# Re-ordering of the start-up phase across all engines of the fused attention and MoE kernel: first-chunk statistics, decay table, weight cast, routing and first scores

A Trainium2 kernel in raw Bass, reviewed for correctness before it was run.

## The reference

~~~python
import numpy as np
import jax
import jax.numpy as jnp
def _softmax(x, axis=-1):
    return jax.nn.softmax(x, axis=axis)
def _gelu(x):
    return jax.nn.gelu(x, approximate=True)
def _silu(x):
    return jax.nn.silu(x)
def _sigmoid(x):
    return jax.nn.sigmoid(x)
def _layernorm(x, axis=-1, eps=1e-05):
    m = jnp.mean(x, axis=axis, keepdims=True)
    v = jnp.var(x, axis=axis, keepdims=True)
    return (x - m) / jnp.sqrt(v + eps)
def _scatter_add(tgt, idx, src, axis=0):
    return tgt.at[idx].add(src)
def _segment_sum(src, seg, n):
    return jax.ops.segment_sum(src, seg, n)
kernel_name = 'mk_prb_d1_jaxref_r8_69f707'
def setup_inputs(seed: int=0):
    np.random.seed(seed)
    _w = jnp.asarray
    def _L0_attn_setup():
        import jax, jax.numpy as jnp
        import numpy as np
        B, S, D = (8, 256, 128)
        EPS = 1e-07
        def _loc_weights(steps):
            idx = jnp.arange(steps)
            location = jnp.abs(idx[None, :] - idx[:, None]).astype(jnp.float32)
            lw = 1.0 / (location + EPS) * (location != 0).astype(jnp.float32)
            return lw
        key = jax.random.key(seed)
        kx, kw = jax.random.split(key)
        x = jax.random.normal(kx, (B, S, D), dtype=jnp.float32)
        limit = float(np.sqrt(6.0 / (D + D)))
        W = jax.random.uniform(kw, (D, D), dtype=jnp.float32, minval=-limit, maxval=limit)
        b = jnp.zeros((D,), dtype=jnp.float32)
        return {'x': x, 'W': W, 'b': b}
    _L0_attn_in = _L0_attn_setup()
    def _L0_ffn_setup():
        import jax, jax.numpy as jnp
        import numpy as np
        BS, SLEN, DIM = (1, 256, 128)
        NUM_EXPERTS, TOP_K = (8, 2)
        HID = 176
        def _masked_grouped_mm(x, w, onehot):
            g = jnp.einsum('tk,gnk->tgn', x, w, preferred_element_type=jnp.float32)
            return jnp.einsum('tgn,tg->tn', g, onehot)
        def moe_forward(x, gate_w, expert_bias, w_up, w_down, shared_w_up, shared_w_down):
            bs, slen, dim = x.shape
            xf = x.reshape(-1, dim)
            scores = jax.nn.sigmoid((xf @ gate_w.T).astype(jnp.float32))
            biased = scores + expert_bias
            _, sel = jax.lax.top_k(biased, TOP_K)
            top_scores = jnp.take_along_axis(scores, sel, axis=-1)
            flat_sel = sel.reshape(-1)
            counts = jnp.bincount(flat_sel, length=NUM_EXPERTS)
            order = jnp.argsort(flat_sel, stable=True)
            scores_sorted = top_scores.reshape(-1)[order]
            token_ids = order // TOP_K
            routed_in = (xf[token_ids] * scores_sorted[:, None]).astype(x.dtype)
            seg = jnp.repeat(jnp.arange(NUM_EXPERTS), counts, total_repeat_length=flat_sel.shape[0])
            onehot = jax.nn.one_hot(seg, NUM_EXPERTS, dtype=jnp.float32)
            h = _masked_grouped_mm(routed_in.astype(jnp.bfloat16), w_up.astype(jnp.bfloat16), onehot)
            h = jnp.square(jax.nn.relu(h.astype(jnp.bfloat16)))
            routed_out = _masked_grouped_mm(h.astype(jnp.bfloat16), w_down.astype(jnp.bfloat16), onehot)
            routed_out = routed_out.astype(jnp.bfloat16).astype(x.dtype)
            hs = jnp.square(jax.nn.relu(xf @ shared_w_up.T))
            shared_out = hs @ shared_w_down.T
            combined = jnp.zeros((flat_sel.shape[0], dim), routed_out.dtype).at[order].set(routed_out)
            out = combined.reshape(-1, TOP_K, dim).sum(axis=1) + shared_out
            return out.reshape(bs, slen, dim)
        key = jax.random.key(seed)
        k = jax.random.split(key, 6)
        s = 0.02
        return {'x': jax.random.normal(k[0], (BS, SLEN, DIM), jnp.float32), 'gate_w': jax.random.normal(k[1], (NUM_EXPERTS, DIM), jnp.float32) * s, 'expert_bias': jnp.zeros((NUM_EXPERTS,), jnp.float32), 'w_up': jax.random.normal(k[2], (NUM_EXPERTS, HID, DIM), jnp.float32) * s, 'w_down': jax.random.normal(k[3], (NUM_EXPERTS, DIM, HID), jnp.float32) * s, 'shared_w_up': jax.random.normal(k[4], (HID, DIM), jnp.float32) * s, 'shared_w_down': jax.random.normal(k[5], (DIM, HID), jnp.float32) * s}
    _L0_ffn_in = _L0_ffn_setup()
    _d = {'L0_attn_x': _L0_attn_in['x'], 'L0_attn_W': _L0_attn_in['W'], 'L0_attn_b': _L0_attn_in['b'], 'L0_ffn_gate_w': _L0_ffn_in['gate_w'], 'L0_ffn_expert_bias': _L0_ffn_in['expert_bias'], 'L0_ffn_w_up': _L0_ffn_in['w_up'], 'L0_ffn_w_down': _L0_ffn_in['w_down'], 'L0_ffn_shared_w_up': _L0_ffn_in['shared_w_up'], 'L0_ffn_shared_w_down': _L0_ffn_in['shared_w_down']}
    _x0 = _d['L0_attn_x']
    _d['L0_attn_x'] = jax.random.normal(jax.random.fold_in(jax.random.key(seed), 1), (16, 256, 128), dtype=_x0.dtype)
    del _x0
    return _d
def reference(L0_attn_x, L0_attn_W, L0_attn_b, L0_ffn_gate_w, L0_ffn_expert_bias, L0_ffn_w_up, L0_ffn_w_down, L0_ffn_shared_w_up, L0_ffn_shared_w_down):
    def _L0_attn_ref(x, W, b):
        import jax, jax.numpy as jnp
        import numpy as np
        B, S, D = (8, 256, 128)
        EPS = 1e-07
        def _loc_weights(steps):
            idx = jnp.arange(steps)
            location = jnp.abs(idx[None, :] - idx[:, None]).astype(jnp.float32)
            lw = 1.0 / (location + EPS) * (location != 0).astype(jnp.float32)
            return lw
        steps = x.shape[1]
        x_tran = jnp.matmul(x, W) + b
        weights = jnp.einsum('bsd,btd->bst', x_tran, x)
        lw = _loc_weights(steps)
        weights = jnp.exp(jnp.tanh(weights * lw))
        off_diag = 1.0 - jnp.eye(steps, dtype=weights.dtype)
        weights = weights * off_diag
        weights = weights / (jnp.sum(weights, axis=-1, keepdims=True) + EPS)
        return jnp.matmul(weights, x)
    def _L0_ffn_ref(x, gate_w, expert_bias, w_up, w_down, shared_w_up, shared_w_down):
        import jax, jax.numpy as jnp
        import numpy as np
        BS, SLEN, DIM = (1, 256, 128)
        NUM_EXPERTS, TOP_K = (8, 2)
        HID = 176
        def _masked_grouped_mm(x, w, onehot):
            g = jnp.einsum('tk,gnk->tgn', x, w, preferred_element_type=jnp.float32)
            return jnp.einsum('tgn,tg->tn', g, onehot)
        def moe_forward(x, gate_w, expert_bias, w_up, w_down, shared_w_up, shared_w_down):
            bs, slen, dim = x.shape
            xf = x.reshape(-1, dim)
            scores = jax.nn.sigmoid((xf @ gate_w.T).astype(jnp.float32))
            biased = scores + expert_bias
            _, sel = jax.lax.top_k(biased, TOP_K)
            top_scores = jnp.take_along_axis(scores, sel, axis=-1)
            flat_sel = sel.reshape(-1)
            counts = jnp.bincount(flat_sel, length=NUM_EXPERTS)
            order = jnp.argsort(flat_sel, stable=True)
            scores_sorted = top_scores.reshape(-1)[order]
            token_ids = order // TOP_K
            routed_in = (xf[token_ids] * scores_sorted[:, None]).astype(x.dtype)
            seg = jnp.repeat(jnp.arange(NUM_EXPERTS), counts, total_repeat_length=flat_sel.shape[0])
            onehot = jax.nn.one_hot(seg, NUM_EXPERTS, dtype=jnp.float32)
            h = _masked_grouped_mm(routed_in.astype(jnp.bfloat16), w_up.astype(jnp.bfloat16), onehot)
            h = jnp.square(jax.nn.relu(h.astype(jnp.bfloat16)))
            routed_out = _masked_grouped_mm(h.astype(jnp.bfloat16), w_down.astype(jnp.bfloat16), onehot)
            routed_out = routed_out.astype(jnp.bfloat16).astype(x.dtype)
            hs = jnp.square(jax.nn.relu(xf @ shared_w_up.T))
            shared_out = hs @ shared_w_down.T
            combined = jnp.zeros((flat_sel.shape[0], dim), routed_out.dtype).at[order].set(routed_out)
            out = combined.reshape(-1, TOP_K, dim).sum(axis=1) + shared_out
            return out.reshape(bs, slen, dim)
        return moe_forward(x, gate_w, expert_bias, w_up, w_down, shared_w_up, shared_w_down)
    x = L0_attn_x
    xn = _layernorm(x, axis=-1)
    x = x + _L0_attn_ref(xn, L0_attn_W, L0_attn_b) + _L0_ffn_ref(xn, L0_ffn_gate_w, L0_ffn_expert_bias, L0_ffn_w_up, L0_ffn_w_down, L0_ffn_shared_w_up, L0_ffn_shared_w_down)
    return x
_drawn_inputs = setup_inputs
def setup_inputs(seed=0):
    import zlib
    import numpy as np
    out = dict(_drawn_inputs(seed))
    spreads = {'L0_attn_b': (0.0, 0.8), 'L0_ffn_expert_bias': (0.0, 0.8)}
    factors = {'L0_ffn_gate_w': 8.0,
     'L0_ffn_w_up': 8.0,
     'L0_ffn_w_down': 8.0,
     'L0_ffn_shared_w_up': 3.717,
     'L0_ffn_shared_w_down': 3.457}
    for name, (base, spread) in spreads.items():
        noise = np.random.default_rng([zlib.crc32(name.encode()), seed]).standard_normal(out[name].shape)
        drawn = base * np.exp(spread * noise) if base else spread * noise
        out[name] = jnp.asarray(drawn.astype(out[name].dtype))
    for name, factor in factors.items():
        out[name] = (out[name] * factor).astype(out[name].dtype)
    return out
~~~

## The kernel before

This version passed the check below.

Parts that the change does not touch are left out, as marked.

~~~python
from contextlib import ExitStack
import concourse.bass as bass
from concourse import mybir
ALU = mybir.AluOpType
ACT = mybir.ActivationFunctionType
F32 = mybir.dt.float32
BF16 = mybir.dt.bfloat16
I32 = mybir.dt.int32
U32 = mybir.dt.uint32
P = 128
D = 128
S = 256
E = 8
HID = 176
TAIL = HID - P
NH = E * HID
KT = NH // P
Q = 2
TILES = 4
CH = TILES * P
LN_EPS = 1e-5
ATT_EPS = 1e-7
W_AT, REST_AT, B_AT, EB_AT, EARLY = 0, D, D + 64, D + 65, D + 65 + E
SUP_AT, SDOWN_AT, STAIL_AT, LATE = 0, P, P + D, P + D + D
def moe_attention_kernel(nc, x, early, late, up, down, out):
    NCH = x.shape[0]
    with ExitStack() as ctx:
        def sb(name, shape, dt=F32):
            return ctx.enter_context(nc.sbuf_tensor(name, shape, dt))
        def ps(name, shape, dt=F32):
            return ctx.enter_context(nc.psum_tensor(name, shape, dt))
        def sem(name):
            return ctx.enter_context(nc.semaphore(name))
        early_sb = sb("early_sb", [P, EARLY])
        late_sb = sb("late_sb", [P, LATE])
        up_raw = sb("up_raw", [P, NH])
        down_raw = sb("down_raw", [P, KT, D])
        upT = sb("upT", [P, NH], BF16)
        downT = sb("downT", [P, KT, D], BF16)
        W_sb = early_sb[:, W_AT:W_AT + D]
        restT = early_sb[:, REST_AT:REST_AT + 64]
        b_sb = early_sb[:, B_AT:B_AT + 1]
        ebias = early_sb[:, EB_AT:EB_AT + E]
        supT = late_sb[:, SUP_AT:SUP_AT + P]
        sdown_main = late_sb[:, SDOWN_AT:SDOWN_AT + D]
        sdown_tail = late_sb[:, STAIL_AT:STAIL_AT + D]
        ident = sb("ident", [P, P])
        ident_b = sb("ident_b", [P, P], BF16)
        dist_i = sb("dist_i", [P, 2 * P], I32)
        dist = sb("dist", [P, 2 * P])
        inv_dist = sb("inv_dist", [P, 2 * P])
        decay = sb("decay", [P, 4 * P])
        minus_half = sb("minus_half", [P, TILES])
        eps = sb("eps", [P, 1])
        std = sb("std", [P, TILES])
        unused = sb("unused", [P, 1])
        x_sb = sb("x_sb", [P, NCH, TILES, D])
        stats = sb("stats", [P, TILES, 6])
        meanvar = sb("meanvar", [P, 2, TILES, 2])
        var_eps = sb("var_eps", [P, TILES])
        rstd = sb("rstd", [P, 2, TILES])
        xn = sb("xn", [P, NCH, TILES, D + 2])
        xnT = sb("xnT", [P, 4, CH])
        xnTb = sb("xnTb", [P, 4, CH], BF16)
        projT = sb("projT", [P, 2, CH])
        weighted = sb("weighted", [P, 2, Q, 2 * S])
        probs = sb("probs", [P, 2, Q, 2 * S])
        rowsum = sb("rowsum", [P, Q, 2])
        rownorm = sb("rownorm", [P, Q, 2])
        scaled = sb("scaled", [P, 2, 2, D])
        resid = sb("resid", [P, 2, TILES, D])
        final = sb("final", [P, NCH, TILES, D])
        gate_sign = sb("gate_sign", [P, 1])
        expneg = sb("expneg", [P, S])
        onep = sb("onep", [P, TILES, E])
        scores = sb("scores", [P, TILES, E])
# ... lines 77 to 93 left out
        out_ps = ps("out_ps", [P, 2 * CH])
        x_loaded = [sem(f"x_loaded{c}") for c in range(NCH)]
        x_first = [sem(f"x_first{h}") for h in range(2)]
        eps_set, std_made, first_rstd = sem("eps_set"), sem("std_made"), sem("first_rstd")
        decay_turned, decay_copied = sem("decay_turned"), sem("decay_copied")
        early_loaded, late_loaded = sem("early_loaded"), sem("late_loaded")
        up_loaded, down_loaded = sem("up_loaded"), sem("down_loaded")
        up_cast, down_cast = sem("up_cast"), sem("down_cast")
        ident_step, ident_made = sem("ident_step"), sem("ident_made")
        iotas_made, ones_set, halves_set = sem("iotas_made"), sem("ones_set"), sem("halves_set")
        fillers_set, decay_step, inverse_made, decay_made = (
            sem("fillers_set"), sem("decay_step"), sem("inverse_made"), sem("decay_made"))
        stats_step, stats_ready, rstd_step, rstd_ready, xn_ready = (
            sem("stats_step"), sem("stats_ready"), sem("rstd_step"), sem("rstd_ready"), sem("xn_ready"))
# ... lines 108 to 127 left out
        WARM = 12
        HALF = NH // 2
        PARTS = ((0, 4), (4, 8), (8, KT))
        K = 2
        MARK = 2.0 ** 127
# ... lines 133 to 141 left out
        LAST = NCH - 1
# ... lines 143 to 154 left out
        def hT_count(c):
            return 16 * (c // 2 + 1)
        block = ctx.enter_context(nc.Block())
        @block.sync
        def _(sp):
            def load_x(c):
                sp.dma_start(x_sb[:, c, :, :].rearrange("p t d -> p (t d)"), x[c, :, :]).then_inc(x_loaded[c], 16)
            def turn(c, t):
                sp.wait_ge(squared, TILES * c + t + 1)
                wait(sp, out_made, TILES * (c - 2) + t + 1)
                sp.dma_start_transpose(hiddenT[:, c % 2, t, :, :], hidden[:, t, :]).then_inc(hT_loaded[c % 2][t], 16)
            def store_last(h):
                sp.wait_ge(final_ready, 2 * LAST + h + 1)
                sp.dma_start(out[LAST, :, 2 * h * D:(2 * h + 2) * D],
                             final[:, LAST, 2 * h:2 * h + 2, :].rearrange("p t d -> p (t d)")).then_inc(stored, 16)
            def store(c):
                sp.wait_ge(final_ready, 2 * (c + 1))
                sp.dma_start(out[c, :, :], final[:, c, :, :].rearrange("p t d -> p (t d)")).then_inc(stored, 16)
            sp.dma_start(x_sb[:, 0, 0:2, :].rearrange("p t d -> p (t d)"), x[0, :, 0:2 * D]).then_inc(x_first[0], 16)
            load_x(1)
            sp.dma_start(late_sb[:, :], late).then_inc(late_loaded, 16)
            for c in range(2, NCH):
                load_x(c)
            for k in range(1, NCH):
                turn(k - 1, 0)
                turn(k - 1, 1)
                turn(k - 1, 2)
                if k >= 2:
                    store(k - 2)
                turn(k - 1, 3)
            for t in range(TILES - 1):
                turn(LAST, t)
            store(LAST - 1)
            store_last(0)
            store_last(1)
            sp.wait_ge(stored, 16 * (NCH + 1))
        @block.gpsimd
        def _(pool):
            g = nc.gpsimd
            g.iota(dist_i[:, 0:2 * P], pattern=[[1, 2 * P]], base=0, channel_multiplier=-1).then_inc(iotas_made, 1)
            g.memset(ident[:, :], 0.0).then_inc(ident_step, 1)
            pool.wait_ge(ident_step, 1)
            g.affine_select(out=ident[:, :], in_=ident[:, :], compare_op=ALU.not_equal, fill=1.0, base=0,
                            pattern=[[-1, P]], channel_multiplier=1).then_inc(ident_made, 1)
            g.memset(minus_half[:, :], -0.5).then_inc(halves_set, 1)
            def rsqrt(c):
                wait(pool, rstd_ready, c - 1)
                pool.wait_ge(stats_ready, c + 1)
# ... lines 203 to 208 left out
                g.tensor_tensor(rstd[:, c % 2, :], var_eps[:, :], minus_half[:, :], ALU.pow).then_inc(rstd_ready, 1)
            def normalize(c, at=0, to=TILES):
                pool.wait_ge(rstd_ready, c)
                for t in range(at, to):
                    g.tensor_scalar(xn[:, c, t, 0:D], x_sb[:, c, t, :], meanvar[:, c % 2, t, 0:1],
                                    rstd[:, c % 2, t:t + 1], ALU.subtract, ALU.mult).then_inc(xn_ready, 1)
# ... lines 215 to 220 left out
            def finish_decay():
                pool.wait_ge(inverse_made, 1)
                for at in (3, 0):
                    g.affine_select(out=decay[:, at * P:(at + 1) * P], in_=decay[:, 0:P],
                                    compare_op=ALU.not_equal, fill=0.0, base=0, pattern=[[-1, P]],
                                    channel_multiplier=1).then_inc(decay_made, 1)
            def narrow(c):
                pool.wait_ge(xT_taken, c + 1)
                wait(pool, h_made, TILES * (c - 3))
# ... lines 230 to 238 left out
                g.tensor_tensor(shidden[:, c % 2, :], srelu[:, c % 2, :], srelu[:, c % 2, :], ALU.mult
                                ).then_inc(sup_squared, 1)
            def add_x(c):
                pool.wait_ge(attn_scaled, c + 1)
                wait(pool, final_ready, 2 * (c - 1))
                g.tensor_tensor(resid[:, c % 2, 0:2, :], scaled[:, c % 2, :, :], x_sb[:, c, 0:2, :], ALU.add
                                ).then_inc(first_resid, 1)
            def square_rest(c):
                pool.wait_ge(rest_taken, c + 1)
                wait(pool, sdown_made, c - 3)
                g.tensor_tensor(rest_hidden[:, c % 4, :], rest_relu[:, c % 2, :], rest_relu[:, c % 2, :], ALU.mult
                                ).then_inc(rest_squared, 1)
            def narrow_ident():
                pool.wait_ge(ident_made, 1)
                g.tensor_copy(ident_b[:, :], ident[:, :]).then_inc(ident_narrowed, 1)
            def cast_down():
                pool.wait_ge(down_loaded, 16)
                g.tensor_copy(downT[:, :, :], down_raw[:, :, :]).then_inc(down_cast, 1)
            g.memset(xn[:, :, :, D:D + 2], 1.0).then_inc(ones_set, 1)
            finish_decay()
            rsqrt(1)
            narrow(0)
            normalize(1)
            mask(0, 0)
            square_rest(0)
            cast_down()
            rsqrt(2)
            narrow(1)
            normalize(2, 0, 2)
            mask(0, 1)
            normalize(2, 2, 4)
            make_gates(1)
            square_rest(1)
            square_shared(0)
            mask(1, 0)
            add_x(0)
            mask(1, 1)
            narrow_ident()
            narrow(2)
            for k in range(2, NCH + 1):
                f, c = k, k - 1
                if k + 1 < NCH:
                    rsqrt(k + 1)
                    normalize(k + 1)
                if f < NCH:
                    square_rest(f)
                add_x(c)
                square_shared(c)
                if f < NCH:
                    make_gates(f)
                    mask(f, 0)
                    mask(f, 1)
                if k + 1 < NCH:
                    narrow(k + 1)
        @block.scalar
        def _(act):
            a = nc.scalar
            act.dma_start(x_sb[:, 0, 2:4, :].rearrange("p t d -> p (t d)"), x[0, :, 2 * D:4 * D]).then_inc(x_first[1], 16)
            act.dma_start(early_sb[:, :], early).then_inc(early_loaded, 16)
            act.dma_start(up_raw[:, :], up).then_inc(up_loaded, 16)
            act.dma_start(down_raw[:, :, :].rearrange("p k d -> p (k d)"), down).then_inc(down_loaded, 16)
            def cast_up(half):
                act.wait_ge(up_loaded, 16)
                cols = slice(half * HALF, (half + 1) * HALF)
                a.activation(upT[:, cols], up_raw[:, cols], ACT.Copy).then_inc(up_cast, 1)
            def root():
                act.wait_ge(eps_set, 1)
                act.wait_ge(stats_ready, 1)
                a.activation(std[:, :], meanvar[:, 0, :, 1], ACT.Sqrt, bias=eps[:, :]).then_inc(std_made, 1)
                a.activation(unused[:, :], eps[:, :], ACT.Exp)
            def copy_decay():
                act.wait_ge(decay_turned, 1)
                a.activation(decay[:, 2 * P:3 * P], out_ps[:, 0:P], ACT.Copy).then_inc(decay_copied, 1)
            def take_xT(c):
                act.wait_ge(xT_made, c + 1)
                wait(act, sup_made, c - 3)
                wait(act, dots_made, Q * (c - 3))
                wait(act, xTb_ready, c - 3)
                a.activation(xnT[:, c % 4, :], small[:, :], ACT.Copy).then_inc(xT_taken, 1)
            def exp_logits(c):
                act.wait_ge(rest_made, c + 1)
                if c == 0:
                    act.wait_ge(sign_set, 2)
                wait(act, expT_made, c)
                a.activation(expneg[:, :], small[:, 0:S], ACT.Exp, scale=gate_sign[:, :]).then_inc(logits_taken, 1)
            def relu_rest(c):
                act.wait_ge(rest_made, c + 1)
                wait(act, rest_squared, c - 1)
                a.activation(rest_relu[:, c % 2, :], small[:, 0:S], ACT.Relu).then_inc(rest_taken, 1)
            def take_pair(c):
                act.wait_ge(top_found, c + 1)
                if c == 0:
                    act.wait_ge(fillers_set, 2)
                wait(act, marks_set, c)
                a.activation(pair[:, :, 0:2], top8[:, :, 0:2], ACT.Copy).then_inc(pair_set, 1)
            def take_proj(c):
                act.wait_ge(proj_made, c + 1)
                wait(act, dots_made, Q * (c - 1))
                a.activation(projT[:, c % 2, :], proj_bank(c)[:, :], ACT.Identity, bias=b_sb).then_inc(proj_taken, 1)
            def take_tanh(c, q):
                act.wait_ge(dots_taken, Q * c + q + 1)
                a.activation(weighted[:, c % 2, q, :], weighted[:, c % 2, q, :], ACT.Tanh).then_inc(tanh_done, 1)
            def take_exp(c, q):
                act.wait_ge(tanh_done, Q * c + q + 1)
                wait(act, attn_made, Q * (c - 2) + q + 1)
                a.activation(probs[:, c % 2, q, :], weighted[:, c % 2, q, :], ACT.Exp).then_inc(exp_done, 1)
            def relu_shared(c):
                act.wait_ge(sup_made, c + 1)
# ... lines 347 to 355 left out
            def square_last():
                t = TILES - 1
                act.wait_ge(hT_loaded[(LAST - 1) % 2][t], hT_count(LAST - 1))
                act.wait_ge(half_taken, 1)
                a.activation(hidden[:, t, 0:HALF], gated[:, t, 0:HALF], ACT.Square).then_inc(half_squared, 1)
                act.wait_ge(h_taken, TILES * NCH)
                a.activation(hidden[:, t, HALF:NH], gated[:, t, HALF:NH], ACT.Square).then_inc(squared, 1)
            def take_turned(part):
                at, to = PARTS[part]
                act.wait_ge(turned, part + 1)
                act.wait_ge(out_made, TILES * (LAST - 1))
                a.activation(hiddenT[:, LAST % 2, TILES - 1, at:to, :].rearrange("p j n -> p (j n)"),
                             turn_at(part)[:, 0:(to - at) * P], ACT.Copy).then_inc(turned_taken[part], 1)
            def square(c, t):
                act.wait_ge(h_taken, TILES * c + t + 1)
                if c >= 1:
                    act.wait_ge(hT_loaded[(c - 1) % 2][t], hT_count(c - 1))
                a.activation(hidden[:, t, :], gated[:, t, :], ACT.Square).then_inc(squared, 1)
            root()
            take_xT(0)
            cast_up(0)
            exp_logits(0)
            act.wait_ge(early_loaded, 16)
            take_proj(0)
            cast_up(1)
            copy_decay()
            take_pair(0)
            relu_rest(0)
            take_tanh(0, 0)
            take_exp(0, 0)
            take_xT(1)
            exp_logits(1)
            relu_rest(1)
            square(0, 0)
            take_proj(1)
            take_tanh(0, 1)
            take_exp(0, 1)
            relu_shared(0)
            take_pair(1)
            square(0, 1)
            square(0, 2)
            take_tanh(1, 0)
            take_exp(1, 0)
            scale_attention(0)
            take_xT(2)
            square(0, 3)
            take_tanh(1, 1)
            take_exp(1, 1)
            for k in range(2, NCH):
                f, c = k, k - 1
                scale_attention(c)
                exp_logits(f)
                relu_rest(f)
                square(c, 0)
                square(c, 1)
                take_pair(f)
                take_proj(f)
                relu_shared(c)
                square(c, 2)
                take_tanh(f, 0)
                take_exp(f, 0)
                if f + 1 < NCH:
                    take_xT(f + 1)
                square(c, 3)
                take_tanh(f, 1)
                take_exp(f, 1)
            relu_shared(LAST)
            scale_attention(LAST)
# ... lines 424 to 427 left out
            take_turned(2)
        @block.vector
        def _(dve):
            v = nc.vector
            def set_constants():
                v.memset(eps[:, :], LN_EPS).then_inc(eps_set, 1)
                v.memset(gate_sign[:, :], 0.0).then_inc(sign_step, 1)
                v.memset(biased[:, :, E:2 * E], -MARK).then_inc(fillers_set, 1)
                v.memset(pair[:, :, 2:E], -MARK).then_inc(fillers_set, 1)
                dve.wait_ge(sign_step, 1)
                for at in (0, 64):
                    v.memset(gate_sign[at:at + E, :], -1.0).then_inc(sign_set, 1)
            def decay_distance():
                dve.wait_ge(iotas_made, 1)
                v.scalar_tensor_tensor(out=dist[:, :], in0=dist_i[:, :], scalar=-1.0, in1=dist_i[:, :],
                                       op0=ALU.mult, op1=ALU.max).then_inc(decay_step, 1)
                dve.wait_ge(decay_step, 1)
                v.tensor_scalar(inv_dist[:, :], dist[:, :], ATT_EPS, None, ALU.add).then_inc(decay_step, 1)
                dve.wait_ge(decay_step, 2)
            def decay_inverse(at, to):
                v.reciprocal(decay[:, at * P:to * P], inv_dist[:, at * P:to * P]).then_inc(inverse_made, 1)
            def norm_stats(c):
                order = (2, 3, 0, 1) if c == 0 else range(TILES)
                if c > 0:
                    dve.wait_ge(x_loaded[c], 16)
                for t in order:
                    if c == 0 and t % 2 == 0:
                        dve.wait_ge(x_first[t // 2], 16)
                    v.bn_stats(stats[:, t, :], x_sb[:, c, t, :]).then_inc(stats_step, 1)
                dve.wait_ge(stats_step, TILES * (c + 1))
                for t in range(TILES):
                    last = v.bn_aggr(meanvar[:, c % 2, t, :], stats[:, t, :])
                last.then_inc(stats_ready, 1)
            def normalize_first():
                dve.wait_ge(std_made, 1)
                v.reciprocal(rstd[:, 0, :], std[:, :]).then_inc(first_rstd, 1)
                dve.wait_ge(first_rstd, 1)
                for t in range(TILES):
                    v.tensor_scalar(xn[:, 0, t, 0:D], x_sb[:, 0, t, :], meanvar[:, 0, t, 0:1],
                                    rstd[:, 0, t:t + 1], ALU.subtract, ALU.mult).then_inc(first_xn_ready, 1)
            def then(c, k):
# ... lines 469 to 474 left out
            def route_scores(c):
                dve.wait_ge(expT_taken, c + 1)
                wait(dve, gates_ready, c)
                v.reciprocal(scores[:, :, :], onep[:, :, :]).then_inc(topk_step, 1)
            def route_bias(c):
                if c == 0:
# ... lines 481 to 498 left out
            def route_gates_first():
                dve.wait_ge(marks_set, 1)
                v.scalar_tensor_tensor(out=gates[:, 0, :, :], in0=marked[:, :, 0:E], scalar=MARK, in1=scores[:, :, :],
                                       op0=ALU.is_equal, op1=ALU.mult).then_inc(gates_ready, 1)
            def weigh(c, q):
                if c == 0 and q == 0:
                    dve.wait_ge(decay_made, 2)
                    dve.wait_ge(decay_copied, 1)
                dve.wait_ge(dots_made, Q * c + q + 1)
                wait(dve, exp_done, Q * (c - 2) + q + 1)
                v.tensor_tensor(weighted[:, c % 2, q, :], dots_bank(c, q), decay[:, :], ALU.mult
                                ).then_inc(dots_taken, 1)
            def gate(c, t):
# ... lines 512 to 519 left out
            def gate_last():
                t = TILES - 1
                dve.wait_ge(h_made, TILES * NCH)
                dve.wait_ge(squared, TILES * LAST)
                for half in range(2):
                    cols = slice(half * HALF, (half + 1) * HALF)
                    share = gates[:, LAST % 2, t, half * E // 2:(half + 1) * E // 2].rearrange(
                        "p (e a) -> p e a", a=1).to_broadcast([P, E // 2, HID])
                    v.scalar_tensor_tensor(out=gated[:, t, cols].rearrange("p (e h) -> p e h", e=E // 2),
                                           in0=h_ps[:, cols].rearrange("p (e h) -> p e h", e=E // 2), scalar=0.0,
                                           in1=share, op0=ALU.max, op1=ALU.mult
                                           ).then_inc(h_taken if half else half_taken, 1)
            def attend_sums(c, q):
                dve.wait_ge(attn_made, Q * c + q + 1)
# ... lines 534 to 537 left out
            def attend_norm(c, q):
                dve.wait_ge(attn_step, 2 * (Q * c + q) + 1)
                v.reciprocal(rownorm[:, q, :], rowsum[:, q, :]).then_inc(attn_step, 1)
            def attend(c):
                dve.wait_ge(attn_step, 2 * (Q * c + 1) + 2)
                for t in range(2):
                    last = v.scalar_tensor_tensor(
                        out=resid[:, c % 2, 2 + t, :], in0=attend_bank(c, 1)[:, t * (D + 1):t * (D + 1) + D],
                        scalar=rownorm[:, 1, t:t + 1], in1=x_sb[:, c, 2 + t, :],
                        op0=ALU.mult, op1=ALU.add)
                last.then_inc(attn_taken, 1)
            def finish(c, h):
                if h == 0:
                    dve.wait_ge(sdown_made, c + 1)
                    dve.wait_ge(first_resid, c + 1)
                else:
                    dve.wait_ge(out_made, TILES * (c + 1))
                    dve.wait_ge(attn_taken, c + 1)
                v.tensor_tensor(final[:, c, 2 * h:2 * h + 2, :], out_bank(h).rearrange("p (t d) -> p t d", t=2),
                                resid[:, c % 2, 2 * h:2 * h + 2, :], ALU.add).then_inc(final_ready, 1)
            set_constants()
            decay_distance()
            decay_inverse(0, 1)
            norm_stats(0)
            normalize_first()
            norm_stats(1)
            decay_inverse(1, 2)
            route_one(0)
            route_scores(0)
            route_bias(0)
            route_top(0)
            weigh(0, 0)
            route_mark(0)
            route_gates_first()
            gate(0, 0)
            weigh(0, 1)
            norm_stats(2)
            gate(0, 1)
            route_one(1)
            route_scores(1)
            route_bias(1)
            route_top(1)
            gate(0, 2)
            route_mark(1)
            weigh(1, 0)
            attend_sums(0, 0)
            attend_norm(0, 0)
            attend_sums(0, 1)
            gate(0, 3)
            attend_norm(0, 1)
            attend(0)
            weigh(1, 1)
            for k in range(2, NCH):
                f, c, o, g = k, k - 1, k - 2, k + 1
                gate(c, 0)
                attend_sums(c, 0)
                attend_norm(c, 0)
                if g < NCH:
                    norm_stats(g)
                gate(c, 1)
                finish(o, 0)
# ... lines 599 to 606 left out
                route_mark(f)
                weigh(f, 0)
                gate(c, 3)
                finish(o, 1)
                weigh(f, 1)
            gate(LAST, 0)
            attend_sums(LAST, 0)
# ... lines 614 to 621 left out
            gate_last()
            at, to = PARTS[1]
            dve.wait_ge(turned, 2)
            dve.wait_ge(out_made, TILES * (LAST - 1))
            v.tensor_copy(hiddenT[:, LAST % 2, TILES - 1, at:to, :].rearrange("p j n -> p (j n)"),
                          turn_at(1)[:, 0:(to - at) * P]).then_inc(turned_taken[1], 1)
            finish(LAST, 0)
            finish(LAST, 1)
        @block.tensor
        def _(pe):
            t_ = nc.tensor
            def transpose_x(c):
                if c == 0:
                    pe.wait_ge(ident_made, 1)
                if c == 1:
                    pe.wait_ge(rest_taken, 1)
                elif c == 2:
                    pe.wait_ge(expT_taken, 2)
                elif c > 2:
                    pe.wait_ge(proj_taken, c)
                for t in range(TILES):
                    if c == 0:
                        pe.wait_ge(first_xn_ready, t + 1)
                    else:
                        pe.wait_ge(xn_ready, TILES * (c - 1) + t + 1)
                    last = t_.transpose(small[:, t * P:(t + 1) * P], xn[:, c, t, 0:D], ident[:, :])
                last.then_inc(xT_made, 1)
            def turn_decay():
                pe.wait_ge(inverse_made, 2)
                t_.transpose(out_ps[:, 0:P], decay[:, P:2 * P], ident[:, :]).then_inc(decay_turned, 1)
            def rest(c):
                if c == 0:
                    pe.wait_ge(early_loaded, 16)
                pe.wait_ge(xT_taken, c + 1)
                for h in range(2):
                    last = t_.matmul(small[64 * h:64 * h + 64, 0:S], restT, xnT[:, c % 4, h * S:(h + 1) * S],
                                     start=True, stop=True)
                last.then_inc(rest_made, 1)
            def transpose_exp(c):
                pe.wait_ge(logits_taken, c + 1)
                if c > 0:
                    pe.wait_ge(rest_taken, c + 1)
                for i in range(2):
                    last = t_.transpose(exp_bank(c)[:, i * P:(i + 1) * P], expneg[:, i * P:(i + 1) * P], ident[:, :])
                last.then_inc(expT_made, 1)
            def project(c):
                if c == 1:
                    pe.wait_ge(proj_taken, 1)
                    pe.wait_ge(xT_taken, 2)
# ... lines 671 to 673 left out
            def dots(c, q):
# ... lines 675 to 679 left out
                for k in range(2):
                    at = q * S + k * P
                    last = t_.matmul(dots_bank(c, q)[:, k * S:(k + 1) * S], xnT[:, c % 4, at:at + P],
                                     projT[:, c % 2, q * S:(q + 1) * S], start=True, stop=True)
                last.then_inc(dots_made, 1)
# ... lines 685 to 696 left out
                    pe.wait_ge(dots_taken, 2)
                else:
                    pe.wait_ge(attn_scaled, c + 1)
                for t in range(2):
                    for k in range(2):
                        last = t_.matmul(attend_bank(c, q)[:, t * (D + 1):(t + 1) * (D + 1)],
                                         probs[:, c % 2, q, k * S + t * P:k * S + (t + 1) * P],
                                         xn[:, c, 2 * q + k, 0:D + 1], start=(k == 0), stop=(k == 1))
                last.then_inc(attn_made, 1)
            def shared_main(c):
                if c == 0:
                    pe.wait_ge(late_loaded, 16)
                    pe.wait_ge(decay_copied, 1)
                if c == LAST:
                    pe.wait_ge(proj_taken, c + 1)
                elif c > 0:
                    pe.wait_ge(attn_taken, c + 1)
                t_.matmul(shared_bank(c), supT, xnT[:, c % 4, :], start=True, stop=True).then_inc(sup_made, 1)
            def up_tile(c, t):
                if c == 0 and t == 0:
                    pe.wait_ge(up_cast, 2)
                    pe.wait_ge(expT_taken, 1)
                if t == 0:
                    pe.wait_ge(xTb_ready, c + 1)
                wait(pe, h_taken, TILES * c + t)
                for at in range(0, NH, CH):
                    to = min(at + CH, NH)
                    last = t_.matmul(h_ps[:, at:to], xnTb[:, c % 4, t * P:(t + 1) * P], upT[:, at:to],
                                     start=True, stop=True)
                last.then_inc(h_made, 1)
            def shared_down_rest(c):
                pe.wait_ge(rest_squared, c + 1)
                if c == 0:
                    pe.wait_ge(attn_taken, 1)
                else:
                    pe.wait_ge(final_ready, 2 * c)
                for i in range(2):
                    for h in range(2):
                        rows = slice(64 * h, 64 * h + 64)
                        t_.matmul(out_at(2 * h + i), rest_hidden[rows, c % 4, i * P:(i + 1) * P],
                                  sdown_tail[rows, :], start=(i == 0 and h == 1), stop=False, skip_group_check=True)
# ... lines 738 to 754 left out
            def turn_last():
                pe.wait_ge(ident_narrowed, 1)
                for part, (at, to) in enumerate(PARTS):
                    if part == 0:
                        pe.wait_ge(half_squared, 1)
                        pe.wait_ge(half_taken, 1)
                    if part == 1:
                        pe.wait_ge(squared, TILES * NCH)
                    for j in range(at, to):
                        last = t_.transpose(turn_at(part)[:, (j - at) * P:(j - at + 1) * P],
                                            hidden[:, TILES - 1, j * P:(j + 1) * P], ident_b[:, :])
                    last.then_inc(turned, 1)
            def down_last():
                t = TILES - 1
                for part, (at, to) in enumerate(PARTS):
                    pe.wait_ge(turned_taken[part], 1)
                    for j in range(at, to):
                        last = t_.matmul(out_at(t), hiddenT[:, LAST % 2, t, j, :], downT[:, j, :],
                                         start=False, stop=(j == KT - 1), skip_group_check=True)
                last.then_inc(out_made, 1)
            def warm_up():
                pe.wait_ge(ident_made, 1)
                for _ in range(WARM):
                    t_.matmul(out_ps[:, 0:P], ident[:, :], ident[:, :], start=True, stop=True)
            warm_up()
            transpose_x(0)
            rest(0)
            project(0)
            transpose_exp(0)
            turn_decay()
            dots(0, 0)
            up_tile(0, 0)
            dots(0, 1)
            transpose_x(1)
            rest(1)
            up_tile(0, 1)
            project(1)
            transpose_exp(1)
            shared_main(0)
            up_tile(0, 2)
            attend(0, 0)
            dots(1, 0)
            attend(0, 1)
            up_tile(0, 3)
            dots(1, 1)
            transpose_x(2)
            down_tile(0, 0)
            for k in range(2, NCH):
                f, c, o = k, k - 1, k - 2
                up_tile(c, 0)
                if k == 2:
                    down_tile(0, 1)
                attend(c, 0)
                rest(f)
                shared_down_rest(o)
                up_tile(c, 1)
                shared_down_main(o)
                down_tile(o, 2)
                transpose_exp(f)
                attend(c, 1)
                up_tile(c, 2)
                project(f)
                shared_main(c)
                down_tile(o, 3)
                dots(f, 0)
                up_tile(c, 3)
                down_tile(c, 0)
                if f + 1 < NCH:
                    transpose_x(f + 1)
                dots(f, 1)
                down_tile(c, 1)
            c, o = LAST, LAST - 1
            up_tile(c, 0)
            shared_main(c)
            attend(c, 0)
            up_tile(c, 1)
            shared_down_rest(o)
            shared_down_main(o)
            up_tile(c, 2)
            down_tile(o, 2)
            attend(c, 1)
            down_tile(o, 3)
            up_tile(c, 3)
            down_tile(c, 0)
            shared_down_rest(c)
# ... lines 840 to 844 left out
def kernel(**inputs):
# ... lines 846 to 852 left out
    NB = x.shape[0]
    NCH = NB // Q
    x_in = x.reshape(NCH, Q, 2, P, D).transpose(0, 3, 1, 2, 4).reshape(NCH, P, TILES * D)
    early = _np.zeros((P, EARLY), f32)
    early[:, W_AT:W_AT + D] = get["L0_attn_W"]
# ... lines 858 to 865 left out
    late[:, SDOWN_AT:SDOWN_AT + D] = sdown[0:P]
    for at in (E, 64 + E):
        late[at:at + TAIL, STAIL_AT:STAIL_AT + D] = sdown[P:HID]
    up = get["L0_ffn_w_up"].reshape(NH, D).T
    down = get["L0_ffn_w_down"].transpose(0, 2, 1).reshape(KT, P, D).transpose(1, 0, 2).reshape(P, KT * D)
    nc = _bacc.Bacc("TRN2", target_bir_lowering=False, num_devices=1)
    arrays, args = {}, []
    for name, a in (("x", x_in), ("early", early), ("late", late), ("up", up), ("down", down)):
        a = _np.ascontiguousarray(a)
        arrays[f"in_{name}"] = a
        args.append(nc.dram_tensor(f"in_{name}", a.shape, _mybir.dt.from_np(a.dtype), kind="ExternalInput").ap())
    args.append(nc.dram_tensor("out_y", (NCH, P, TILES * D), _mybir.dt.float32, kind="ExternalOutput").ap())
    moe_attention_kernel(nc, *args)
    r = _run(nc, [arrays], core_ids=[0])
    y = r.results[0]["out_y"].reshape(NCH, P, Q, 2, D).transpose(0, 2, 3, 1, 4)
    return _np.ascontiguousarray(y.reshape(NB, S, D))
~~~

## The change

The change shortens the prologue before the steady loop. The third chunk of x is loaded and normalised earlier, and the square-root activation table is warmed by a dummy call while x is still in flight. The expert up-weights are cast in one instruction, and the decay reciprocal is cut into three pieces that fit around the first statistics. Routing and the first expert tile now come ahead of the first attention scores, and the GpSimd, ScalarE, VectorE and TensorE orders are rearranged to match.

~~~diff
--- before.py
+++ after.py
@@ -52,9 +52,9 @@
         decay = sb("decay", [P, 4 * P])
         minus_half = sb("minus_half", [P, TILES])
         eps = sb("eps", [P, 1])
         std = sb("std", [P, TILES])
-        unused = sb("unused", [P, 1])
+        unused = sb("unused", [P, 2])
         x_sb = sb("x_sb", [P, NCH, TILES, D])
         stats = sb("stats", [P, TILES, 6])
         meanvar = sb("meanvar", [P, 2, TILES, 2])
         var_eps = sb("var_eps", [P, TILES])
@@ -171,10 +171,11 @@
                 sp.wait_ge(final_ready, 2 * (c + 1))
                 sp.dma_start(out[c, :, :], final[:, c, :, :].rearrange("p t d -> p (t d)")).then_inc(stored, 16)
             sp.dma_start(x_sb[:, 0, 0:2, :].rearrange("p t d -> p (t d)"), x[0, :, 0:2 * D]).then_inc(x_first[0], 16)
             load_x(1)
+            load_x(2)
             sp.dma_start(late_sb[:, :], late).then_inc(late_loaded, 16)
-            for c in range(2, NCH):
+            for c in range(3, NCH):
                 load_x(c)
             for k in range(1, NCH):
                 turn(k - 1, 0)
                 turn(k - 1, 1)
@@ -255,16 +256,16 @@
                 pool.wait_ge(down_loaded, 16)
                 g.tensor_copy(downT[:, :, :], down_raw[:, :, :]).then_inc(down_cast, 1)
             g.memset(xn[:, :, :, D:D + 2], 1.0).then_inc(ones_set, 1)
             finish_decay()
+            narrow(0)
             rsqrt(1)
-            narrow(0)
             normalize(1)
+            rsqrt(2)
+            square_rest(0)
+            narrow(1)
             mask(0, 0)
-            square_rest(0)
             cast_down()
-            rsqrt(2)
-            narrow(1)
             normalize(2, 0, 2)
             mask(0, 1)
             normalize(2, 2, 4)
             make_gates(1)
@@ -296,17 +297,17 @@
             act.dma_start(x_sb[:, 0, 2:4, :].rearrange("p t d -> p (t d)"), x[0, :, 2 * D:4 * D]).then_inc(x_first[1], 16)
             act.dma_start(early_sb[:, :], early).then_inc(early_loaded, 16)
             act.dma_start(up_raw[:, :], up).then_inc(up_loaded, 16)
             act.dma_start(down_raw[:, :, :].rearrange("p k d -> p (k d)"), down).then_inc(down_loaded, 16)
-            def cast_up(half):
+            def cast_up():
                 act.wait_ge(up_loaded, 16)
-                cols = slice(half * HALF, (half + 1) * HALF)
-                a.activation(upT[:, cols], up_raw[:, cols], ACT.Copy).then_inc(up_cast, 1)
+                a.activation(upT[:, :], up_raw[:, :], ACT.Copy).then_inc(up_cast, 1)
             def root():
                 act.wait_ge(eps_set, 1)
+                a.activation(unused[:, 0:1], eps[:, :], ACT.Sqrt)
                 act.wait_ge(stats_ready, 1)
                 a.activation(std[:, :], meanvar[:, 0, :, 1], ACT.Sqrt, bias=eps[:, :]).then_inc(std_made, 1)
-                a.activation(unused[:, :], eps[:, :], ACT.Exp)
+                a.activation(unused[:, 1:2], eps[:, :], ACT.Exp)
             def copy_decay():
                 act.wait_ge(decay_turned, 1)
                 a.activation(decay[:, 2 * P:3 * P], out_ps[:, 0:P], ACT.Copy).then_inc(decay_copied, 1)
             def take_xT(c):
@@ -372,21 +373,20 @@
                     act.wait_ge(hT_loaded[(c - 1) % 2][t], hT_count(c - 1))
                 a.activation(hidden[:, t, :], gated[:, t, :], ACT.Square).then_inc(squared, 1)
             root()
             take_xT(0)
-            cast_up(0)
             exp_logits(0)
+            cast_up()
             act.wait_ge(early_loaded, 16)
             take_proj(0)
-            cast_up(1)
+            take_pair(0)
             copy_decay()
-            take_pair(0)
             relu_rest(0)
-            take_tanh(0, 0)
-            take_exp(0, 0)
             take_xT(1)
             exp_logits(1)
             relu_rest(1)
+            take_tanh(0, 0)
+            take_exp(0, 0)
             square(0, 0)
             take_proj(1)
             take_tanh(0, 1)
             take_exp(0, 1)
@@ -444,9 +444,9 @@
                 dve.wait_ge(decay_step, 1)
                 v.tensor_scalar(inv_dist[:, :], dist[:, :], ATT_EPS, None, ALU.add).then_inc(decay_step, 1)
                 dve.wait_ge(decay_step, 2)
             def decay_inverse(at, to):
-                v.reciprocal(decay[:, at * P:to * P], inv_dist[:, at * P:to * P]).then_inc(inverse_made, 1)
+                v.reciprocal(decay[:, at:to], inv_dist[:, at:to]).then_inc(inverse_made, 1)
             def norm_stats(c):
                 order = (2, 3, 0, 1) if c == 0 else range(TILES)
                 if c > 0:
                     dve.wait_ge(x_loaded[c], 16)
@@ -556,23 +556,24 @@
                 v.tensor_tensor(final[:, c, 2 * h:2 * h + 2, :], out_bank(h).rearrange("p (t d) -> p t d", t=2),
                                 resid[:, c % 2, 2 * h:2 * h + 2, :], ALU.add).then_inc(final_ready, 1)
             set_constants()
             decay_distance()
-            decay_inverse(0, 1)
+            decay_inverse(0, P)
+            decay_inverse(P, P + P // 2)
             norm_stats(0)
+            decay_inverse(P + P // 2, 2 * P)
             normalize_first()
             norm_stats(1)
-            decay_inverse(1, 2)
+            norm_stats(2)
             route_one(0)
             route_scores(0)
             route_bias(0)
             route_top(0)
-            weigh(0, 0)
             route_mark(0)
             route_gates_first()
             gate(0, 0)
+            weigh(0, 0)
             weigh(0, 1)
-            norm_stats(2)
             gate(0, 1)
             route_one(1)
             route_scores(1)
             route_bias(1)
@@ -646,9 +647,9 @@
                         pe.wait_ge(xn_ready, TILES * (c - 1) + t + 1)
                     last = t_.transpose(small[:, t * P:(t + 1) * P], xn[:, c, t, 0:D], ident[:, :])
                 last.then_inc(xT_made, 1)
             def turn_decay():
-                pe.wait_ge(inverse_made, 2)
+                pe.wait_ge(inverse_made, 3)
                 t_.transpose(out_ps[:, 0:P], decay[:, P:2 * P], ident[:, :]).then_inc(decay_turned, 1)
             def rest(c):
                 if c == 0:
                     pe.wait_ge(early_loaded, 16)
@@ -713,9 +714,9 @@
                     pe.wait_ge(attn_taken, c + 1)
                 t_.matmul(shared_bank(c), supT, xnT[:, c % 4, :], start=True, stop=True).then_inc(sup_made, 1)
             def up_tile(c, t):
                 if c == 0 and t == 0:
-                    pe.wait_ge(up_cast, 2)
+                    pe.wait_ge(up_cast, 1)
                     pe.wait_ge(expT_taken, 1)
                 if t == 0:
                     pe.wait_ge(xTb_ready, c + 1)
                 wait(pe, h_taken, TILES * c + t)
@@ -781,10 +782,10 @@
             rest(0)
             project(0)
             transpose_exp(0)
             turn_decay()
+            up_tile(0, 0)
             dots(0, 0)
-            up_tile(0, 0)
             dots(0, 1)
             transpose_x(1)
             rest(1)
             up_tile(0, 1)
~~~

## The check

The check is the build for the chip, then a run in the instruction-level simulator with its race detector on. The run must end, and the outputs must be finite and agree with the reference within bounds. The ways it can end:

A. it passes
B. a data race: two accesses to the same memory (SBUF, PSUM or DRAM) that nothing orders, a PSUM bank conflict among them
C. a semaphore race: a wait that different increments can meet, or an increment or clear that is not ordered with a wait and can change what the wait sees
D. deadlock or hang: instructions wait on each other for ever, whether the build finds the cycle, the simulator stops, or the run times out
E. NaN or inf turns up in an output or on the way
F. wrong values: finite, but they differ from the reference by more than the check allows
G. a read of memory that was never written or still holds another tile's data, or an access out of bounds
H. the build refuses the kernel: no space, an operand or instruction that the hardware rules do not allow, or a check of the builder such as low-precision accumulation
I. the chip stops the program with an error

## The review, before the run

**Deadlock.** The new orders were followed engine by engine.
- PE now runs `up_tile(0, 0)` before `dots(0, 0)`. It needs `up_cast` 1, `expT_taken` 1 and `xTb_ready` 1.
- `cast_up()` follows `exp_logits(0)` and waits only for a DMA. `route_one(0)` needs `transpose_exp(0)`, which is earlier on PE. `narrow(0)` needs only `take_xT(0)`, with `finish_decay` ahead of it.
- VectorE runs `gate(0, 0)` before `weigh(0, 0)`, which agrees with the PE swap.
- `route_mark(0)` should need `take_pair(0)`, which waits on `route_top(0)`. Nothing on that path needs `copy_decay`, now placed after it.
- ScalarE runs `take_xT(1)` before `take_tanh(0, 0)`. It needs `transpose_x(1)`, hence `rest_taken` 1 (issued earlier) and `normalize(1)`, which precedes every new GpSimd wait.
- GpSimd `narrow(1)` ahead of `mask(0, 0)` needs `xT_taken` 2, and ScalarE issues that before `take_exp(0, 0)`. No cycle was found.

**Counts.**
- `inverse_made` now gets three increments, all from VectorE. `turn_decay` waits for 3, and `finish_decay` waits for 1 and touches only columns `0:P` and `3P:4P`. The pieces 0–128, 128–192 and 192–256 cover the table.
- `up_cast` gets one increment and the wait is 1.
- `stats_step` reaches 4, 8, 12 and `stats_ready` 1, 2, 3, in the old order. `rstd_ready`, `xn_ready` and `xTb_ready` keep their order.
- Each x chunk has its own DMA semaphore, so moving `load_x(2)` is harmless.

**`meanvar[:, 0]` and `rstd[:, 0]`.** `norm_stats(2)` now overwrites `meanvar[:, 0]` soon after `normalize_first`.
- ScalarE's read in `root` is closed by `dve.wait_ge(std_made, 1)`. The reads in `normalize_first` are earlier on the same engine.
- GpSimd's `rsqrt(2)` overwrites `rstd[:, 0]` after `stats_ready` 3, which a VectorE instruction later than those reads raises. The passing code already relies on in-order completion in `last.then_inc(stats_ready, 1)`, where one increment covers four writes.
- `var_eps` is kept by `wait(pool, rstd_ready, c - 1)`.

**`stats`.** `bn_aggr` of chunk 1 reads it and `bn_stats` of chunk 2 rewrites it, with only a DMA wait between. This is write-after-read on one in-order engine. `finish_decay` already has the same pattern: its first select reads `decay[:, 0:P]` and the next writes it with no wait, and that version passed. Write-after-write is covered by `stats_step` 8.

**`decay`.** `weigh` reads all four blocks. Blocks 0 and 3 come through `decay_made` 2 and block 2 through `decay_copied`. Block 1 is ordered by the chain `inverse_made` 3, `decay_turned`, `decay_copied`.

**Least trust: PSUM banks freed by `weigh(0, 0)`.** Formerly both `h_taken` 1 and `xT_taken` 2 implied `dots_taken` 1. Now neither does.
- PE work between `transpose_x(1)` and `up_tile(0, 2)` can therefore overlap the read of `dots_bank(0, 0)`. That work is `rest(1)`, `up_tile(0, 1)`, which writes `h_ps`, `project(1)`, `transpose_exp(1)` and `shared_main(0)`.
- `rest(1)` writes `small`. The wait on `rest_taken` suggests `transpose_exp(1)` does too. `shared_main(0)` waits on `decay_copied`, which points to the first bank of `out_ps`.
- `project(1)` waits on `proj_taken` 1, the right guard if chunks 0 and 1 share a bank apart from the dots banks. The definition of `proj_bank` is not shown.
- From `up_tile(0, 2)` on, `h_taken` 2 follows both `weigh` calls, so `attend(0, 0)` and `dots(1, 0)` are no worse off than before.

**Other buffers.**
- `expneg` is guarded by `expT_made`. `rest_relu` alternates by chunk.
- `small` is guarded by `rest_taken` 1 before `transpose_x(1)`.
- `upT` is fully written before its only gate.
- `unused` now has two columns, so the two dummy results do not overlap.

**Build and numerics.** The one caller of `cast_up` and every caller of `decay_inverse` use the new signatures. `HALF` remains in use. The dummy `Sqrt` reads `eps` after `eps_set` and its result is never read. The arithmetic is unchanged, and SBUF grows by one column.

Chances: A 80%, B 11%, C 2%, D 3%, E 0.5%, F 1.5%, G 1%, H 0.5%, I 0.5%.

Forecast: A

## The result

The version failed with a data race.

~~~text
RaceCondition: Single-core race (core 0)
WRITE(stats) without proper synchronization with prior op READ(stats) which is DVE instruction #29, but this WRITE is only synchronized with DVE instructions through #28.
Prior Instruction I-809 : DVE BNStatsAggregate wait:S[stats_step]>=8 out=[dt.float32@meanvar_set+8:[[16, 128], [1, 2]]] in=[dt.float32@stats_set:[[24, 128], [1, 6]]] 
Current Instruction I-814 : DVE BNStats wait:S[x_loaded2]>=16 out=[dt.float32@stats_set:[[24, 128], [1, 6]]] in=[dt.float32@x_sb_set+1024:[[4096, 128], [1, 128]]]  update:S[stats_step]++1
~~~

## The repair

A later version passed the same check. Against the failing version:

~~~diff
--- before.py
+++ after.py
@@ -49,19 +49,19 @@
         dist_i = sb("dist_i", [P, 2 * P], I32)
         dist = sb("dist", [P, 2 * P])
         inv_dist = sb("inv_dist", [P, 2 * P])
         decay = sb("decay", [P, 4 * P])
         minus_half = sb("minus_half", [P, TILES])
         eps = sb("eps", [P, 1])
         std = sb("std", [P, TILES])
         unused = sb("unused", [P, 2])
         x_sb = sb("x_sb", [P, NCH, TILES, D])
-        stats = sb("stats", [P, TILES, 6])
+        stats = sb("stats", [P, 2, TILES, 6])
         meanvar = sb("meanvar", [P, 2, TILES, 2])
         var_eps = sb("var_eps", [P, TILES])
         rstd = sb("rstd", [P, 2, TILES])
         xn = sb("xn", [P, NCH, TILES, D + 2])
         xnT = sb("xnT", [P, 4, CH])
         xnTb = sb("xnTb", [P, 4, CH], BF16)
         projT = sb("projT", [P, 2, CH])
         weighted = sb("weighted", [P, 2, Q, 2 * S])
         probs = sb("probs", [P, 2, Q, 2 * S])
@@ -257,20 +257,20 @@
                 g.tensor_copy(downT[:, :, :], down_raw[:, :, :]).then_inc(down_cast, 1)
             g.memset(xn[:, :, :, D:D + 2], 1.0).then_inc(ones_set, 1)
             finish_decay()
             narrow(0)
             rsqrt(1)
             normalize(1)
             rsqrt(2)
             square_rest(0)
             narrow(1)
+            cast_down()
             mask(0, 0)
-            cast_down()
             normalize(2, 0, 2)
             mask(0, 1)
             normalize(2, 2, 4)
             make_gates(1)
             square_rest(1)
             square_shared(0)
             mask(1, 0)
             add_x(0)
             mask(1, 1)
@@ -380,20 +380,20 @@
             take_proj(0)
             take_pair(0)
             copy_decay()
             relu_rest(0)
             take_xT(1)
             exp_logits(1)
             relu_rest(1)
             take_tanh(0, 0)
             take_exp(0, 0)
+            take_proj(1)
             square(0, 0)
-            take_proj(1)
             take_tanh(0, 1)
             take_exp(0, 1)
             relu_shared(0)
             take_pair(1)
             square(0, 1)
             square(0, 2)
             take_tanh(1, 0)
             take_exp(1, 0)
             scale_attention(0)
@@ -447,22 +447,24 @@
             def decay_inverse(at, to):
                 v.reciprocal(decay[:, at:to], inv_dist[:, at:to]).then_inc(inverse_made, 1)
             def norm_stats(c):
                 order = (2, 3, 0, 1) if c == 0 else range(TILES)
                 if c > 0:
                     dve.wait_ge(x_loaded[c], 16)
                 for t in order:
                     if c == 0 and t % 2 == 0:
                         dve.wait_ge(x_first[t // 2], 16)
-                    v.bn_stats(stats[:, t, :], x_sb[:, c, t, :]).then_inc(stats_step, 1)
+                    v.bn_stats(stats[:, c % 2, t, :], x_sb[:, c, t, :]).then_inc(stats_step, 1)
                 dve.wait_ge(stats_step, TILES * (c + 1))
+                if c == 2:
+                    dve.wait_ge(first_xn_ready, TILES)
                 for t in range(TILES):
-                    last = v.bn_aggr(meanvar[:, c % 2, t, :], stats[:, t, :])
+                    last = v.bn_aggr(meanvar[:, c % 2, t, :], stats[:, c % 2, t, :])
                 last.then_inc(stats_ready, 1)
             def normalize_first():
                 dve.wait_ge(std_made, 1)
                 v.reciprocal(rstd[:, 0, :], std[:, :]).then_inc(first_rstd, 1)
                 dve.wait_ge(first_rstd, 1)
                 for t in range(TILES):
                     v.tensor_scalar(xn[:, 0, t, 0:D], x_sb[:, 0, t, :], meanvar[:, 0, t, 0:1],
                                     rstd[:, 0, t:t + 1], ALU.subtract, ALU.mult).then_inc(first_xn_ready, 1)
             def then(c, k):
~~~

## Which parts matter

Each of these was run through the same check:

- the repair without its part at lines 266 to 267 (from `mask(0, 0)`) of the failing version: passed the check
- the repair without its part at lines 389 to 390 (from `square(0, 0)`) of the failing version: passed the check
- only the part of the repair at lines 58 to 58 (from `stats = sb("stats", [P, TILES, 6])`) of the failing version: was refused by the build ("IndexError: index 2 for dimension 1 is out of range [0, 2) for [128, 2, 4, 6]. Note bass does not support negative indexing. /   line 879, in kernel: moe_attention_kernel(nc, *args) /   line 429, in moe_attention_kernel: @block.vector")
- only the part of the repair at lines 456 to 459 (from `v.bn_stats(stats[:, t, :], x_sb[:, c, t, :]).then_inc(stats_step, 1)`) of the failing version: was refused by the build ("IndexError: too many indices for AP: access pattern is 3-dimensional, but 4 were indexed /   line 881, in kernel: moe_attention_kernel(nc, *args) /   line 429, in moe_attention_kernel: @block.vector")
- the repair without its part at lines 58 to 58 (from `stats = sb("stats", [P, TILES, 6])`) of the failing version: was refused by the build ("IndexError: too many indices for AP: access pattern is 3-dimensional, but 4 were indexed /   line 881, in kernel: moe_attention_kernel(nc, *args) /   line 429, in moe_attention_kernel: @block.vector")
- the repair without its part at lines 456 to 459 (from `v.bn_stats(stats[:, t, :], x_sb[:, c, t, :]).then_inc(stats_step, 1)`) of the failing version: was refused by the build ("IndexError: index 2 for dimension 1 is out of range [0, 2) for [128, 2, 4, 6]. Note bass does not support negative indexing. /   line 879, in kernel: moe_attention_kernel(nc, *args) /   line 429, in moe_attention_kernel: @block.vector")

## Why

**The fault.** The change places `norm_stats(2)` directly after `norm_stats(1)` on VectorE. `stats` is one buffer, `[P, TILES, 6]`, shared by all chunks. The `bn_aggr` calls of chunk 1 read it, and the `bn_stats` calls of chunk 2 rewrite it. Between the two stands only `dve.wait_ge(x_loaded[c], 16)`, which a DMA raises and which says nothing about VectorE.

**The tool's numbers.** Counting VectorE instructions from 1, without waits:
- `set_constants` is 1–6 and `decay_distance` is 7–8.
- The first two `decay_inverse` pieces are 9–10.
- `norm_stats(0)` is 11–14 (`bn_stats`) and 15–18 (`bn_aggr`).
- The third `decay_inverse` piece is 19.
- `normalize_first` is 20 and 21–24.
- `norm_stats(1)` has `bn_stats` at 25–28 and its first `bn_aggr` at 29.

#29 is therefore `bn_aggr` of chunk 1, tile 0. Its output `meanvar_set+8` and its wait `stats_step>=8` agree. The eighth `stats_step` increment comes from #28, so that wait proves completion through #28 and no further. The writer reads `x_sb_set+1024`, which is chunk 2, tile 0 (2 × 4 × 128), and it writes the `stats` row that #29 reads.

**Why the earlier version passed.** There `weigh(0, 0)` stood between the two calls and waited on `decay_copied` 1. That came from `copy_decay`, which waits on `decay_turned`. `turn_decay` in turn waited on `inverse_made` 2, and `decay_inverse(1, 2)`, issued on VectorE after `norm_stats(1)`, raised it. The wait thus proved that the chunk 1 aggregates were finished. The change moves `norm_stats(2)` ahead of `weigh(0, 0)` and the last `decay_inverse` piece ahead of `norm_stats(1)`, and this incidental order goes. Reuse between chunks 0 and 1 stays closed: `std_made` depends on `stats_ready` 1, which follows #18.

**What cures it.** `stats` becomes `[P, 2, TILES, 6]`, indexed by `c % 2` in both `bn_stats` and `bn_aggr`. Chunk 2 now rewrites the half last read by #15–18, and the wait for `stats_step` 8 covers everything through #28. In general, the `stats_step` wait in `norm_stats(c - 1)` covers the aggregates of chunk c − 2. This is a real ordering and does not merely quiet the check. The declaration and the indexing must go together: either alone, or the repair without either, is refused by the build with an `IndexError`.

**What has nothing to do with it.** The repair without the `cast_down` move passed, and so did the repair without the `take_proj(1)` move. Dropping both together was not run, but neither touches `stats`.

**Not settled.** `dve.wait_ge(first_xn_ready, TILES)` sits in the same part as the index change and was never tried apart. By the code it looks redundant: the `stats_step` wait for 12 already proves completion past #21–24, the readers of `meanvar[:, 0]`. A smaller repair would keep one buffer and put `dve.wait_ge(stats_ready, c)` before the `bn_stats` calls when `c > 0`. That was not run, and it gives up the overlap that two buffers allow.

## On a chip

Harm on a chip is not shown and looks unlikely. The Trainium skill's page "VectorE: DVE Perf Modes" measures stale data for a same-engine read-after-write with nothing between and says one intervening VectorE op removes it; it measures no write-after-read between two instructions. Here three `bn_aggr` instructions stand between the reader and the writer on one strict-FIFO engine, and no chip run is shown.

## The review in hindsight

The review found the exact buffer and pair: "`bn_aggr` of chunk 1 reads it and `bn_stats` of chunk 2 rewrites it, with only a DMA wait between." It then closed the suspicion with "This is write-after-read on one in-order engine." That took issue order as proof that the read had finished. A later increment proves earlier completions only to code ordered after a wait on it, directly or through other waits, and no wait between the two uses covered the aggregates.

The supporting precedent, two selects in `finish_decay`, came from GpSimd. Why the check accepts that pair is not shown, and it says nothing of VectorE. VectorE's own code pointed the other way: `set_constants` puts `dve.wait_ge(sign_step, 1)` between the memset of all of `gate_sign` and the two that overwrite parts of it, a plain same-engine overwrite.

The review walked the reorder for lost orderings of PSUM banks, noting that two waits no longer implied `dots_taken` 1. The same question put to `stats` gives the answer from visible lines: `weigh(0, 0)`, `decay_copied`, `decay_turned`, `inverse_made` 2, and `decay_inverse(1, 2)` after `norm_stats(1)`. The diff removes that chain. The review named PSUM banks as its point of least trust, while the real pair was treated as closed.

## What to carry to other kernels

When a reorder brings two uses of a single-buffered scratch tile together on one engine, list the waits that remain between the last read and the next write. Find the highest instruction of that engine they prove complete; issue order did not satisfy this race detector here for a VectorE write after a VectorE read. Also ask which unrelated waits used to supply the order, since moving a distant instruction can remove it. If two halves alternate, check that a wait standing between the uses reaches past the older reader, as the `stats_step` wait does here.
